# A change to a kernel

A Trainium2 kernel in raw Bass for eight cores. Each change is traced through the code before it is run; then its result is given, and at the end why.

## The inputs

From the reference program:

~~~python
kernel_name = 'mk_recurrent_d1_jaxref_1024_a8fac0'
~~~

The reference program's inputs, by name, type and shape, before any split over the cores:

~~~text
L0_attn_hidden_states: float32 [16, 2048, 1024]
L0_attn_x0_mu: float32 [1024]
L0_attn_x0_w: float32 [160, 1024]
L0_attn_x2_w: float32 [1024, 160]
L0_attn_x_bias: float32 [5, 1024]
L0_attn_r_w: float32 [512, 1024]
L0_attn_w_w1: float32 [64, 1024]
L0_attn_w_w2: float32 [512, 64]
L0_attn_w_b2: float32 [512]
L0_attn_k_w: float32 [512, 1024]
L0_attn_v_w: float32 [1024, 1024]
L0_attn_g_w: float32 [1024, 1024]
L0_attn_bonus: float32 [4, 128]
L0_attn_gn_w: float32 [1024]
L0_attn_gn_b: float32 [1024]
L0_attn_o_w: float32 [1024, 1024]
L0_ffn_w_gate: int32 [3072, 1024]
L0_ffn_w_up: int32 [3072, 1024]
L0_ffn_w_down: int32 [1024, 3072]
~~~

## The kernel

This version passes the check below. Parts that the changes do not touch are left out, as marked.

~~~python
import numpy as np
import concourse.bass as bass
import concourse.mybir as mybir
from concourse.bass_utils import run_bass_kernel_spmd
F32 = mybir.dt.float32
BF16 = mybir.dt.bfloat16
I32 = mybir.dt.int32
U8 = mybir.dt.uint8
AF = mybir.ActivationFunctionType
ALU = mybir.AluOpType
AX = mybir.AxisListType
B, L, D = 16, 2048, 1024
NCORES = 8
SPC = B // NCORES
T = 512
NMT = L // T
NST = T // 128
TH = T // 2
NC = D // 128
KD, VD, NH, DK, DV, CH = 512, 1024, 4, 128, 256, 32
GLR, LR, HHID = 64, 32, 3072
NHC = HHID // 128
EPS = 1e-5
INV127 = 1.0 / 127.0
NCH = T // CH
W33 = NCH * 33
def host_consts():
    t = np.arange(128)
    sel = np.tile((t[:, None] < t[None, :]).astype(np.uint8), (1, NH))
    ident = np.zeros((128, 64), np.int32)
    ident[t, t // 2] = np.where(t % 2, 0x3F800000, 0x3F80)
    return {"c_ident": ident, "c_sel": sel}
IR, IW, IK, IV, IG = 0, 1, 2, 3, 4
X0_ORDER = [IR, IK, IV, IG, IW]
def host_weights(inp):
    d = {}
    def lhsT_tiles(w):
        o, i = w.shape
        return np.ascontiguousarray(w.T.reshape(i // 128, 128, o).transpose(1, 0, 2))
    def halves(w):
        return np.stack([lhsT_tiles(w[0:512]), lhsT_tiles(w[512:1024])])
# ... lines 42 to 67 left out
    wd = np.asarray(inp["L0_ffn_w_down"])
    gu = np.stack([wg.reshape(NHC, 128, NC, 128).transpose(0, 3, 2, 1),
                   wu.reshape(NHC, 128, NC, 128).transpose(0, 3, 2, 1)], axis=2)
    d["w_gu"] = np.ascontiguousarray(gu)
    d["w_fd"] = np.ascontiguousarray(
        wd.T.reshape(NHC, 128, 2, 512).transpose(2, 1, 0, 3))
    return d
WSHAPES = {
# ... lines 76 to 82 left out
    "w_x0mu": ([128, NC], F32),
    "w_gu": ([NHC, 128, 2, NC, 128], I32), "w_fd": ([2, 128, NHC, 512], I32),
    "c_ident": ([128, 64], I32), "c_sel": ([128, NH * 128], U8),
}
N_MT = SPC * NMT
LAST = N_MT - 1
NGU = 6
RING = ["r", "k", "v0", "v1", "g0", "g1", "o0", "o1"]
LAST_CAST_GU = [3 if h < 4 else 2 + (h + h // 4) % 4 for h in range(NHC)]
LAST_CAST_RING = [3, 3, 3, 3, 4, 4, 1, 1]
LAST_CAST_WD = [[0, 0, 0, 0], [0, 0, 0, 0]]
LAST_CAST = 5
MIX_POS = {IW: 0, IR: 1, IK: 2, IV: 3, IG: 4}
XIN_SLOT = {IW: 0, IR: 1, IK: 0, IV: 1, IG: 0}
def tally(uses):
    casts = plain = kept = 0
    for i, last in uses:
        if i <= last:
            casts += 1
            kept += i == last
        else:
            plain += 1
    return casts, plain, kept
def gu_counts(it, hc):
    return tally([(i, LAST_CAST_GU[h]) for i in range(it + 1)
                  for h in range(hc % NGU, NHC, NGU) if (i, h) <= (it, hc)])
def ring_counts(it, j):
    return tally([(i, LAST_CAST_RING[h]) for i in range(it + 1)
                  for h in range(j % 4, 8, 4) if (i, h) <= (it, j)])
def wd_counts(it, half, g):
    return tally([(i, LAST_CAST_WD[h][g]) for i in range(it + 1)
                  for h in range(2) if (i, h) <= (it, half)])
def build_program():
    nc = bass.Bass("TRN2", target_bir_lowering=False,
                   dynamic_dma_scratch_size=8192)
    x_d = nc.dram_tensor("x", [SPC, L, D], F32, kind="ExternalInput").ap()
    out_d = nc.dram_tensor("out", [SPC, L, D], F32, kind="ExternalOutput").ap()
    wdr = {n: nc.dram_tensor(n, shp, dt, kind="ExternalInput").ap()
           for n, (shp, dt) in WSHAPES.items()}
    kept_gu = nc.dram_tensor("kept_gu", [NHC, 128, 2, NC, 128], BF16).ap()
    kept_ring = nc.dram_tensor("kept_ring", [8, 128, NC, 512], BF16).ap()
    kept_wd = nc.dram_tensor("kept_wd", [2, 4, 128, 6, 512], BF16).ap()
    ring_src = [wdr["w_r"], wdr["w_k"], wdr["w_v"][0], wdr["w_v"][1],
                wdr["w_g"][0], wdr["w_g"][1], wdr["w_o"][0], wdr["w_o"][1]]
    A = nc.alloc_sbuf_tensor
# ... lines 128 to 140 left out
    sb_smask = A("sb_smask", [128, W33], BF16)
    sb_wd = A("sb_wd", [128, NHC, 512], BF16)
    sb_gu = A("sb_gu", [128, NGU, 2, NC, 128], BF16)
    sb_hall = A("sb_hall", [128, NHC, T], BF16)
    sb_xnT = A("sb_xnT", [128, NC, T], BF16)
    sb_dT = A("sb_dT", [128, NC, T], BF16)
    sb_xin = A("sb_xin", [128, 2, NC, T], BF16)
    sb_v = A("sb_v", [128, NST, VD], BF16)
    sb_gate = A("sb_gate", [128, NST, VD], BF16)
    sb_q = A("sb_q", [128, NH, T], BF16)
# ... lines 151 to 161 left out
    sb_ogT = A("sb_ogT", [128, NC, 128], BF16)
# ... lines 163 to 181 left out
    xnt = [dT_f[:, 3072:4096], sb_x5[:].rearrange("p s t -> p (s t)")]
# ... lines 183 to 205 left out
    PB = [nc.alloc_psum_tensor("PB%d" % i, [128, 512], F32) for i in range(8)]
    GB = [PB[0], PB[2]]
    UB = [PB[1], PB[3]]
    PM = PB[4:8]
# ... lines 210 to 216 left out
    def S(name):
        if name not in sems:
            sems[name] = nc.alloc_semaphore(name)
        return sems[name]
# ... lines 221 to 234 left out
    (a_stat, a_x5, a_silu, a_h1, a_q, a_k, a_we, a_exE, a_exI, a_exS, a_dd,
     a_v, a_g, a_D, a_ksT, a_ogT) = (S("a_" + n) for n in (
         "stat", "x5", "silu", "h1", "q", "k", "we", "exE", "exI", "exS", "dd",
         "v", "g", "D", "ksT", "ogT"))
    (v_init, v_xnt, v_xnT, v_xin0, v_mx, v_xin, v_h, v_qk, v_dg, v_scan, v_suf,
     v_fac, v_S, v_o, v_sel, v_bn, v_og, v_sg, v_out) = (
         S("v_" + n) for n in (
             "init", "xnt", "xnT", "xin0", "mx", "xin", "h", "qk", "dg", "scan",
             "suf", "fac", "S", "o", "sel", "bn", "og", "sg", "out"))
    (t_xn, t_gu, t_x0, t_mx, t_w1, t_r, t_k, t_w2, t_dg, t_v, t_g, t_mt, t_ks,
     t_o, t_ow, t_wd, t_D, t_og, t_O) = (S("t_" + n) for n in (
         "xn", "gu", "x0", "mx", "w1", "r", "k", "w2", "dg", "v", "g", "mt",
         "ks", "o", "ow", "wd", "D", "og", "O"))
    p_ln, p_gn, p_mean, p_msq, p_var, p_ve = (
        S("p_" + n) for n in ("ln", "gn", "mean", "msq", "var", "ve"))
    d_rep = {n: S("d_rep%d" % n) for n in (IR, IK, IV, IG)}
    d_xp = [S("d_xp0"), S("d_xp1")]
    p_init, v_lbn = S("p_init"), S("v_lbn")
    d_sel, v_ones, t_gnb, a_gnb, a_wx = (S("d_sel"), S("v_ones"), S("t_gnb"), S("a_gnb"), S("a_wx"))
    with nc.Block() as pre:
        first_x = d_x + d_xp
        all_sems = [s_ for s_ in sems.values() if s_ not in first_x + [d_id]]
        n_sp = len(all_sems) // 10
        @pre.sync
        def _(e):
            for j in range(NST):
                e.sem_clear(first_x[j])
                e.dma_start(x_first[j], x_d[0, j * 128:(j + 1) * 128, :]
                            ).then_inc(first_x[j], 16)
            for s_ in all_sems[:n_sp]:
                e.sem_clear(s_)
        @pre.gpsimd
        def _(e):
            for s_ in all_sems[n_sp::4]:
                e.sem_clear(s_)
        @pre.scalar
        def _(e):
            e.sem_clear(d_id)
            e.dma_start(sb_id[:].bitcast(I32), wdr["c_ident"]).then_inc(d_id, 16)
            for s_ in all_sems[n_sp + 1::4]:
                e.sem_clear(s_)
        @pre.vector
        def _(e):
            for s_ in all_sems[n_sp + 2::4]:
                e.sem_clear(s_)
        @pre.tensor
        def _(e):
            for s_ in all_sems[n_sp + 3::4]:
                e.sem_clear(s_)
    def tok(it, t):
        s, m = divmod(it, NMT)
        return s, slice(m * T + t * 128, m * T + (t + 1) * 128)
    def out_banks(it, t):
        return PB[2:4] if it == LAST and t == 2 else P_o
    def d_unit(u):
        return (u % 4, u // 4)
    def sync_program(e):
        def load_x(it, j):
            n = 4 * it + j
            s, ts = tok(it, j)
            if j < 2:
                e.wait_ge(t_v, 8 * it)
            else:
                e.wait_ge(v_xnt, n - 1)
            e.dma_start(x_ln[j % 2], x_d[s, ts, :]).then_inc(d_x[j % 2], 16)
        def load_res(it, t):
            s, ts = tok(it, t)
            if t < 2:
                e.wait_ge(t_g, 8 * (it + 1))
            else:
                e.wait_ge(t_D, 8 * it + 5)
            e.dma_start(res[t], x_d[s, ts, :]).then_inc(d_res[t], 16)
        def store_out(it, t):
            s, ts = tok(it, t)
            e.wait_ge(v_out, 4 * it + t + 1)
            if it == LAST and t == 3:
                e.dma_start(out_d[s, ts, 0:512], res[t][:, 0:512]
                            ).then_inc(d_out[t], 16)
                e.wait_ge(v_out, 4 * it + t + 2)
                e.dma_start(out_d[s, ts, 512:1024], res[t][:, 512:1024]
                            ).then_inc(d_out[t], 16)
                return
            e.dma_start(out_d[s, ts, :], res[t]).then_inc(d_out[t], 16)
        def replicate_x5(it, n):
            if n == IG:
                e.wait_ge(t_mx, 10 * it + 2 * MIX_POS[IR] + 2)
            else:
                e.wait_ge(a_x5, it + 1)
            for j in range(4):
                e.dma_start(x5_rep[n][32 * j:32 * j + 32, :], x5_src[n]
                            ).then_inc(d_rep[n], 16)
        def keep_gu(it, hc):
            if it != LAST_CAST_GU[hc]:
                return
            e.wait_ge(d_gu[hc % NGU], 16 * gu_counts(it, hc)[0])
            e.dma_start(kept_gu[hc], sb_gu[:, hc % NGU]
                        ).then_inc(k_gu[hc % NGU], 16)
        def keep_ring(it, j):
            if it != LAST_CAST_RING[j]:
                return
            e.wait_ge(d_ring[j % 4], 32 * ring_counts(it, j)[0])
            e.dma_start(kept_ring[j], sb_ring[:, j % 4]
                        ).then_inc(k_ring[j % 4], 16)
        def keep_wd(it, half, g):
            if it != LAST_CAST_WD[half][g]:
                return
            e.wait_ge(d_wd[g], 32 * wd_counts(it, half, g)[0])
            e.dma_start(kept_wd[half, g], sb_wd[:, 6 * g:6 * g + 6, :]
                        ).then_inc(k_wd[g], 16)
        e.dma_start(sb_sel[:], wdr["c_sel"]).then_inc(d_sel, 16)
        for it in range(N_MT):
            nxt = it + 1 < N_MT
            keep_gu(it, 4)
            keep_gu(it, 5)
            replicate_x5(it, IR)
            replicate_x5(it, IK)
            replicate_x5(it, IV)
            for hc in range(6, 9):
                keep_gu(it, hc)
            replicate_x5(it, IG)
            keep_gu(it, 9)
            keep_ring(it, 2)
            for hc in range(10, 13):
                keep_gu(it, hc)
            keep_ring(it, 3)
            for hc in range(13, 17):
                keep_gu(it, hc)
            keep_ring(it, 4)
            for hc in range(17, 22):
                keep_gu(it, hc)
            if nxt:
                load_x(it + 1, 0)
                load_x(it + 1, 1)
            keep_ring(it, 5)
            keep_gu(it, 22)
            keep_gu(it, 23)
            load_res(it, 0)
            load_res(it, 1)
            if nxt:
                load_x(it + 1, 2)
            for g in range(4):
                keep_wd(it, 0, g)
            if nxt:
                load_x(it + 1, 3)
            keep_ring(it, 6)
            keep_ring(it, 7)
            if nxt:
                for hc in range(4):
                    keep_gu(it + 1, hc)
            load_res(it, 2)
            load_res(it, 3)
            store_out(it, 0)
            for g in range(4):
                keep_wd(it, 1, g)
            store_out(it, 1)
            if nxt:
                keep_ring(it + 1, 0)
                keep_ring(it + 1, 1)
            store_out(it, 2)
            store_out(it, 3)
        for t in range(NST):
            e.wait_ge(d_out[t], 16 * (N_MT + t // 3))
    def pool_program(e):
        def cast_gu(it, hc):
            if it > LAST_CAST_GU[hc]:
                return
            n = it * NHC + hc
            sl = hc % NGU
            if n >= NGU:
                e.wait_ge(t_gu, n - NGU + 1)
                kept = gu_counts(*divmod(n - NGU, NHC))[2]
                if kept:
                    e.wait_ge(k_gu[sl], 16 * kept)
            e.dma_start(sb_gu[:, sl], wdr["w_gu"][hc],
                        max_dma_last_dim=8192).then_inc(d_gu[sl], 16)
        def cast_ring(it, j, p):
# ... lines 411 to 419 left out
            elif j < 4 and it:
                e.wait_ge(t_O, 4 * it)
            elif j == 4:
                e.wait_ge(t_r, it + 1)
# ... lines 424 to 453 left out
        def ln_rstd(it, j):
# ... lines 455 to 466 left out
            e.wait_ge(a_stat, stats)
            e.wait_ge(v_xnt, n - 3)
            e.tensor_scalar(out=lr[:, 0:1], in0=st[:, 0:1], scalar1=1.0 / D,
                            scalar2=None, op0=ALU.mult)
# ... lines 471 to 482 left out
        def gn_rstd(it, t):
            n = 4 * it + t
            e.wait_ge(v_bn, n + 1)
            if n:
                e.wait_ge(v_og, n)
            e.tensor_scalar(out=sb_ve[:], in0=sb_mv[:, :, 1], scalar1=EPS,
                            scalar2=None, op0=ALU.add).then_inc(p_ve, 1)
            e.wait_ge(p_ve, n + 1)
            e.tensor_tensor(out=sb_rs[:], in0=sb_ve[:], in1=sb_mh[:],
                            op=ALU.pow).then_inc(p_gn, 1)
# ... lines 493 to 544 left out
        for it in range(N_MT):
# ... lines 546 to 582 left out
    def scalar_program(e):
        def load_gu(it, hc):
            if it >= N_MT or it <= LAST_CAST_GU[hc]:
                return
            sl = hc % NGU
            kept = gu_counts(it, hc)[2]
            if it <= LAST_CAST + 1:
                e.wait_ge(k_gu[sl], 16 * kept)
            e.dma_start(sb_gu[:, sl], kept_gu[hc]).then_inc(l_gu[sl], 16)
        def load_ring(it, j):
            if it >= N_MT or it <= LAST_CAST_RING[j]:
                return
            sl = j % 4
            kept = ring_counts(it, j)[2]
            if it <= LAST_CAST + 1:
                e.wait_ge(k_ring[sl], 16 * kept)
            e.dma_start(sb_ring[:, sl], kept_ring[j]).then_inc(l_ring[sl], 16)
        def load_wd(it, half, g):
            if it >= N_MT or it <= LAST_CAST_WD[half][g]:
                return
            k = 2 * it + half
            if g < 3:
                e.wait_ge(t_wd, 3 * (k - 1) + g + 1)
            if it <= LAST_CAST + 1:
                e.wait_ge(k_wd[g], 16 * wd_counts(it, half, g)[2])
            e.dma_start(sb_wd[:, 6 * g:6 * g + 6, :], kept_wd[half, g]
                        ).then_inc(l_wd[g], 16)
        def ln_stat(it, j):
            n = 4 * it + j
            src = x_ln[j % 2]
            e.wait_ge(d_x[j % 2], 16 * (n // 2))
            e.wait_ge(p_ln, n - 3)
            e.wait_ge(v_h, NHC * it)
            e.drain()
            e.activation(out=junk, in_=src, func=AF.Copy,
                         bias=0.0, scale=1.0, accum_out=sb_ls[:, j, 0:1])
            e.drain()
            e.activation(out=junk, in_=src, func=AF.Square,
                         accum_out=sb_ls[:, j, 1:2]).then_inc(a_stat, 1)
        def silu_gu(it, hc):
            p = hc % 2
            n = it * NHC + hc
            e.wait_ge(t_gu, n + 1)
            if n >= 2:
                e.wait_ge(v_h, n - 1)
            e.activation(out=sb_scr[:, p, :], in_=GB[p][:], func=AF.Silu,
                         bias=0.0, scale=INV127).then_inc(a_silu, 1)
            load_gu(*divmod(n + NGU, NHC))
        def silu_down(it, u):
            t, half = d_unit(u)
            e.wait_ge(t_D, 8 * it + u + 1)
            if u == 0 and it:
                e.wait_ge(v_sg, 4 * it)
            e.activation(out=gff[:, t * D + half * 512:t * D + half * 512 + 512],
                         in_=PB[u % 2][:], func=AF.Silu, bias=0.0, scale=INV127
                         ).then_inc(a_D, 1)
        def copy_ksT(it, t):
            e.wait_ge(t_ks, 4 * it + t + 1)
            e.activation(out=sb_ksT[:].rearrange("p h t -> p (h t)"),
                         in_=P_tr[:, 0:512], func=AF.Copy, bias=0.0, scale=1.0
                         ).then_inc(a_ksT, 1)
        def copy_ogT(it, t):
            n = 4 * it + t
            e.wait_ge(t_og, n + 1)
            if n:
                e.wait_ge(t_O, n)
            e.activation(out=sb_ogT[:].rearrange("p c t -> p (c t)"), in_=P_og,
                         func=AF.Copy, bias=0.0, scale=1.0).then_inc(a_ogT, 1)
        def decay_exps(it):
            for h in range(NH):
                e.wait_ge(t_w2, 4 * it + h + 1)
                if h == 0:
                    e.wait_ge(v_init, 1)
                    if it:
                        e.wait_ge(v_sg, 4 * it)
                e.activation(out=sb_wc[:, h, :, 1:33],
# ... lines 659 to 684 left out
        for j in range(NST):
            e.wait_ge(t_xn, j + 1)
            e.activation(out=sb_xnT[:, :, j * 128:(j + 1) * 128],
                         in_=P_first[j % 2].rearrange("p (c t) -> p c t", c=NC),
                         func=AF.Copy, bias=0.0, scale=1.0).then_inc(v_xnT, 1)
        def copy_gn(k):
            dst = (sb_gnw, sb_gnb)[k // 2][:]
            e.wait_ge(t_gnb, k + 1)
            e.activation(out=dst[:, 512 * (k % 2):512 * (k % 2) + 512],
                         in_=PM[k % 2][:], func=AF.Copy, bias=0.0, scale=1.0
                         ).then_inc(a_gnb, 1)
# ... lines 696 to 706 left out
        for it in range(N_MT):
# ... lines 708 to 777 left out
            for t in range(NST):
# ... lines 779 to 786 left out
                if t == 1:
# ... lines 788 to 790 left out
                    load_wd(it, 1, 2)
                elif t == 2:
                    copy_ogT(it, 1)
                silu_down(it, 2 * t + 1)
                if t == 1:
                    load_wd(it, 1, 3)
            if nxt:
                copy_ogT(it, 2)
                silu_gu(it + 1, 0)
                copy_ogT(it, 3)
                silu_gu(it + 1, 1)
    def vector_program(e):
        def make_h(it, hc):
            p = hc % 2
            n = it * NHC + hc
            e.wait_ge(a_silu, n + 1)
            if hc == 0 and it:
                e.wait_ge(t_D, 8 * it)
            e.scalar_tensor_tensor(out=sb_hall[:, hc, :], in0=UB[p][:],
                                   scalar=INV127, in1=sb_scr[:, p, :],
                                   op0=ALU.mult, op1=ALU.mult).then_inc(v_h, 1)
        def ln_xnt(it, j):
            n = 4 * it + j
            e.wait_ge(p_ln, n + 1)
            if n >= 2:
                e.wait_ge(t_xn, n - 1)
            e.tensor_scalar(out=xnt[j % 2],
                            in0=x_ln[j % 2] if it else x_first[j],
                            scalar1=sb_lr[:, j, 0:1], op0=ALU.subtract,
                            scalar2=sb_lr[:, j, 4:5], op1=ALU.mult
                            ).then_inc(v_xnt, 1)
        def copy_xnT(it, j):
            n = 4 * it + j
            e.wait_ge(t_xn, n + 1)
            if j == 0 and it:
                e.wait_ge(t_gu, NHC * it)
            e.tensor_copy(out=sb_xnT[:, :, j * 128:(j + 1) * 128],
                          in_=P_tr.rearrange("p (c t) -> p c t", c=NC)
                          ).then_inc(v_xnT, 1)
        def shift_and_xin0(it):
            if it and it % NMT == 0:
                e.wait_ge(t_ow, 4 * it)
                e.memset(sb_stash[:], 0.0)
                e.memset(sb_S[:].rearrange("p h v -> p (h v)"), 0.0)
                e.memset(sb_Sb[:].rearrange("p h v -> p (h v)"), 0.0)
            if it == 0:
                e.wait_ge(d_cst, 32)
                e.wait_ge(v_xnT, 4)
            e.drain()
            e.tensor_tensor(out=sb_dT[:, :, 0:1], in0=sb_stash[:],
                            in1=sb_xnT[:, :, 0:1], op=ALU.subtract)
            e.tensor_tensor(out=sb_dT[:, :, 1:T], in0=sb_xnT[:, :, 0:T - 1],
                            in1=sb_xnT[:, :, 1:T], op=ALU.subtract)
            e.drain()
            e.tensor_copy(out=sb_stash[:], in_=sb_xnT[:, :, T - 1:T])
            for c in range(NC):
                e.tensor_scalar(out=sb_xin[:, 1, c, :], in0=sb_dT[:, c, :],
                                scalar1=sb_x0mu[:, c:c + 1], scalar2=None,
                                op0=ALU.mult)
            e.drain()
            e.tensor_tensor(out=sb_xin[:, 1], in0=sb_xin[:, 1], in1=sb_xnT[:],
                            op=ALU.add).then_inc(v_xin0, 1)
        def mix_half(it, n, half):
# ... lines 854 to 856 left out
            if half == 0:
                if n == IW:
                    if it:
                        e.wait_ge(t_g, 8 * it)
                        e.wait_ge(d_out[0], 16 * it)
                        e.wait_ge(d_out[1], 16 * it)
                elif n == IR:
                    e.wait_ge(t_x0, it + 1)
                elif n == IK:
                    e.wait_ge(t_w1, it + 1)
                elif n == IV:
                    e.wait_ge(t_r, it + 1)
                else:
                    e.wait_ge(t_k, it + 1)
            for j in range(4):
# ... lines 872 to 876 left out
        def mix_sum(it, n):
            p = XIN_SLOT[n]
            e.drain()
            e.tensor_tensor(out=sb_xin[:, p], in0=sb_xin[:, p], in1=sb_xnT[:],
                            op=ALU.add).then_inc(v_xin, 1)
        def bcast(g):
            return g.unsqueeze(2).broadcast_to([128, NH * NCH, CH])
        def chunks(x):
            return x[:].rearrange("p h (c j) -> p (h c) j", j=CH)
        def flat(x):
            return x[:].rearrange("p h t -> p (h t)")
        def qk_product(it):
            e.wait_ge(a_q, 4 * it + 4)
            e.wait_ge(a_k, 4 * it + 4)
            if it:
                e.wait_ge(t_mt, 4 * it)
            e.tensor_tensor(out=flat(sb_x64), in0=flat(sb_q), in1=flat(sb_k),
                            op=ALU.mult).then_inc(v_qk, 1)
        def clear_pads(it):
            e.memset(sb_wc[:, :, :, 0:1], 0.0)
        def copy_diag(it):
            e.wait_ge(t_dg, it + 1)
            e.tensor_copy(out=sb_diag[:], in_=PM[3][:, 0:16]).then_inc(v_dg, 1)
        def factors(it):
            for h in range(NH):
                e.wait_ge(a_we, 4 * it + h + 1)
                w1d = sb_wc[:, h].rearrange("p c j -> p (c j)")
                e.tensor_tensor_scan(out=w1d, data0=sb_smask[:], data1=w1d,
                                     initial=0.0, op0=ALU.mult, op1=ALU.add
                                     ).then_inc(v_scan, 1)
            e.drain()
            if it:
                e.wait_ge(t_og, 4 * it)
            for h in range(NH):
                e.tensor_tensor(out=suf[:, h], in0=sb_wc[:, h, :, 1:33],
                                in1=sb_wc[:, h, :, 32:33].broadcast_to(
                                    [128, NCH, 32]),
                                op=ALU.subtract).then_inc(v_suf, 1)
            e.wait_ge(a_exE, 4 * it + 4)
            e.tensor_tensor(out=flat(sb_q), in0=flat(sb_q), in1=flat(sb_qt),
                            op=ALU.mult)
            e.wait_ge(a_exI, 4 * it + 4)
            e.tensor_tensor(out=flat(sb_ke), in0=flat(sb_ke), in1=flat(sb_k),
                            op=ALU.mult)
            e.wait_ge(a_dd, it + 1)
# ... lines 922 to 943 left out
            def half_blocks(x, half):
                return x[:].rearrange("p h (b f j) -> p (h b) f j", f=2, j=64
                                      )[:, :, half, :].rearrange(
                                          "p b (c j) -> p b c j", j=CH)
# ... lines 948 to 960 left out
        def select_scores(it, t):
            e.wait_ge(t_mt, 4 * it + t + 1)
            if it == 0 and t == 0:
                e.wait_ge(d_sel, 16)
            e.copy_predicated(out=sb_mt[:].rearrange("p h t -> p (h t)"),
                              mask=sb_sel[:], data=P_mt[:]).then_inc(v_sel, 1)
        def update_state(it, t):
            e.wait_ge(t_ow, 4 * it + t + 1)
            for h in range(NH):
                e.scalar_tensor_tensor(
                    out=sb_S[:, h, :], in0=sb_S[:, h, :],
                    scalar=sb_GS[:, 4 * h + t:4 * h + t + 1],
                    in1=P_w[h // 2][:, 256 * (h % 2):256 * (h % 2) + 256],
                    op0=ALU.mult, op1=ALU.add)
            e.drain()
            e.tensor_copy(out=sb_Sb[:].rearrange("p h v -> p (h v)"),
                          in_=sb_S[:].rearrange("p h v -> p (h v)")
                          ).then_inc(v_S, 1)
        def evac_o(it, t):
            for h in range(NH):
                if h % 2 == 0:
                    e.wait_ge(t_o, 8 * it + 2 * t + h // 2 + 1)
                i = e.scalar_tensor_tensor(
                    out=o_sb[:, 256 * h:256 * h + 256],
                    in0=sb_v[:, t, 256 * h:256 * h + 256],
                    scalar=sb_diag[:, 4 * t + h:4 * t + h + 1],
                    in1=P_o[h // 2][:, 256 * (h % 2):256 * (h % 2) + 256],
                    op0=ALU.mult, op1=ALU.add)
                if h % 2:
                    i.then_inc(v_o, 1)
        def group_stats(it, t):
            e.drain()
            for h in range(NH):
                e.bn_stats(out=sb_bs[:, h, :], in_=o_sb[:, 256 * h:256 * h + 256])
            e.drain()
            for h in range(NH):
                i = e.bn_aggr(out=sb_mv[:, h, :], in_=sb_bs[:, h, :])
            i.then_inc(v_bn, 1)
        def group_norm(it, t):
# ... lines 1000 to 1014 left out
            e.tensor_tensor(out=sb_gate[:, t, :], in0=z_sb, in1=sb_gate[:, t, :],
                            op=ALU.mult).then_inc(v_og, 1)
        def output(it, t):
            if t >= 2:
                e.drain()
            po = out_banks(it, t)
            if it == LAST and t == 3:
                e.wait_ge(a_D, 8 * it + 8)
                e.wait_ge(d_res[t], 16 * (it + 1))
                for half in range(2):
                    hs = slice(512 * half, 512 * half + 512)
                    e.wait_ge(t_O, 4 * it + t + 1 + half)
                    e.tensor_tensor(
                        out=sg_sb[:, hs], in0=po[half][:],
# ... lines 1029 to 1034 left out
                return
            e.wait_ge(t_O, 4 * it + t + 1)
            e.wait_ge(a_D, 8 * it + 5 + t)
            for half in range(2):
# ... lines 1039 to 1050 left out
        def first_stat(j):
            e.wait_ge(d_x[j] if j < 2 else d_xp[j - 2], 16)
            e.bn_stats(out=sb_bs[:, 2 * (j % 2), :], in_=x_first[j][:, 0:512])
            e.bn_stats(out=sb_bs[:, 2 * (j % 2) + 1, :],
                       in_=x_first[j][:, 512:1024])
            e.drain()
            e.bn_aggr(out=sb_lr[:, j, 0:2],
                      in_=sb_bs[:, 2 * (j % 2):2 * (j % 2) + 2, :].rearrange(
                          "p a b -> p (a b)")).then_inc(v_lbn, 1)
# ... lines 1060 to 1081 left out
        for it in range(N_MT):
# ... lines 1083 to 1117 left out
            make_h(it, 20)
            mix_half(it, IG, 1)
            mix_sum(it, IG)
            make_h(it, 21)
            make_h(it, 22)
            make_h(it, 23)
            if nxt:
                ln_xnt(it + 1, 0)
            select_scores(it, 0)
            for t in range(NST):
                evac_o(it, t)
                update_state(it, t)
                if nxt:
                    copy_xnT(it + 1, t)
                group_stats(it, t)
                if t < 3:
                    select_scores(it, t + 1)
                if nxt and t < 3:
                    ln_xnt(it + 1, t + 1)
                group_norm(it, t)
                if t >= 2:
                    output(it, t - 2)
            if nxt:
                shift_and_xin0(it + 1)
                make_h(it + 1, 0)
            output(it, 2)
            if nxt:
                make_h(it + 1, 1)
            output(it, 3)
    def tensor_program(e):
        def warm(k):
            for _ in range(k):
                e.matmul(PM[0][:, 0:128], sb_id[:], sb_id[:], start=True,
                         stop=True)
        def xn_transpose(it, j):
            n = 4 * it + j
            e.wait_ge(v_xnt, n + 1)
            if it:
                e.wait_ge(a_ksT, 4 * (it - 1) + j + 1)
            elif j >= 2:
                e.wait_ge(v_xnT, n - 1)
            dst = P_tr if it else P_first[j % 2]
            for c in range(NC):
                i = e.transpose(dst[:, c * 128:(c + 1) * 128],
                                xnt[j % 2][:, c * 128:(c + 1) * 128], sb_id[:])
            i.then_inc(t_xn, 1)
        def gate_up(it, hc):
            p = hc % 2
            n = it * NHC + hc
            sl = n % NGU
            casts, plain, _ = gu_counts(it, hc)
            if it <= LAST_CAST_GU[hc]:
                e.wait_ge(d_gu[sl], 16 * casts)
            else:
                e.wait_ge(l_gu[sl], 16 * plain)
            if hc < 2:
                e.wait_ge(v_xnT, 4 * (it + 1))
                if it:
                    e.wait_ge(a_D, 8 * it - 1)
                    e.wait_ge(v_sel, 4 * it)
            else:
                e.wait_ge(v_h, n - 1)
            for c in range(NC):
                e.matmul(GB[p][:], sb_gu[:, sl, 0, c, :], sb_xnT[:, c, :],
                         start=(c == 0), stop=(c == NC - 1))
            if hc == 0 and it:
                e.wait_ge(a_D, 8 * it)
            for c in range(NC):
                i = e.matmul(UB[p][:], sb_gu[:, sl, 1, c, :], sb_xnT[:, c, :],
                             start=(c == 0), stop=(c == NC - 1))
            i.then_inc(t_gu, 1)
        def wait_ring(it, j):
            casts, plain, _ = ring_counts(it, j)
            if it <= LAST_CAST_RING[j]:
                e.wait_ge(d_ring[j % 4], 32 * casts)
            else:
                e.wait_ge(l_ring[j % 4], 16 * plain)
        def wait_wd(it, half, g):
            casts, plain, _ = wd_counts(it, half, g)
            if it <= LAST_CAST_WD[half][g]:
                e.wait_ge(d_wd[g], 32 * casts)
            else:
                e.wait_ge(l_wd[g], 16 * plain)
        def mix_round(it, n, half):
            if half:
                e.wait_ge(v_mx, 40 * it + 8 * MIX_POS[n] + 4)
            elif n != IW:
                e.wait_ge(d_rep[n], 64 * (it + 1))
            for j in range(4):
# ... lines 1207 to 1214 left out
        def wait_xin(it, n):
            e.wait_ge(v_xin, 5 * it + MIX_POS[n] + 1)
        def scores(it, t):
            if t == 0:
                e.wait_ge(v_fac, it + 1)
                e.wait_ge(v_h, NHC * (it + 1))
            else:
                e.wait_ge(v_sel, 4 * it + t)
            b = 128 * t
            for h in range(NH):
                o0 = 128 * h
                for c in range(4):
                    q0 = b + 32 * c
                    e.matmul(P_mt[32 * c:32 * c + 32, o0 + 32 * c:o0 + 32 * c + 32],
                             sb_ke[:, h, q0:q0 + 32], sb_q[:, h, q0:q0 + 32],
                             start=True, stop=True, tile_position=(0, 32 * c),
                             skip_group_check=True)
                for c in range(2):
                    q0 = b + 32 * c
                    e.matmul(P_mt[32 * c:32 * c + 32, o0 + 64:o0 + 128],
                             sb_x64[:, h, q0:q0 + 32],
                             sb_x64[:, h, b + 64:b + 128],
                             start=True, stop=True, tile_position=(0, 32 * c),
                             skip_group_check=True)
                for c in (2, 0):
                    q0 = b + 32 * c
                    i = e.matmul(P_mt[32 * c:32 * c + 32,
                                      o0 + 32 * c + 32:o0 + 32 * c + 64],
                                 sb_k[:, h, q0:q0 + 32],
                                 sb_q[:, h, q0 + 32:q0 + 64],
                                 start=True, stop=True, tile_position=(0, 32 * c),
                                 skip_group_check=True)
            i.then_inc(t_mt, 1)
        def ks_transpose(it, t):
            if t == 0:
                e.wait_ge(v_h, NHC * (it + 1))
            elif it + 1 < N_MT:
                e.wait_ge(v_xnT, 4 * (it + 1) + t)
            else:
                e.wait_ge(a_ksT, 4 * it + t)
            for h in range(NH):
                i = e.transpose(P_tr[:, h * 128:(h + 1) * 128],
                                sb_ks[:, h, 128 * t:128 * t + 128], sb_id[:])
            i.then_inc(t_ks, 1)
        def out_and_kv(it, t):
            e.wait_ge(v_sel, 4 * it + t + 1)
            e.wait_ge(a_ksT, 4 * it + t + 1)
            if t:
                e.wait_ge(v_S, 4 * it + t)
                e.wait_ge(v_o, 8 * it + 2 * t)
                if t == 3:
                    e.wait_ge(v_sg, 4 * it + 1)
            for h in range(NH):
                po = P_o[h // 2][:, 256 * (h % 2):256 * (h % 2) + 256]
                vv = sb_v[:, t, h * 256:(h + 1) * 256]
                if t == 0:
                    e.wait_ge(a_g, 8 * it + 5 + h // 2)
                e.matmul(po, sb_mt[:, h, :], vv, start=True, stop=False,
                         skip_group_check=True)
                i = e.matmul(po, sb_qt[:, h, 128 * t:128 * t + 128],
                             sb_Sb[:, h, :], start=False, stop=True,
                             skip_group_check=True)
                if h % 2:
                    i.then_inc(t_o, 1)
            if t >= 2:
                e.wait_ge(a_ogT, 4 * it + t - 1)
            for h in range(NH):
                pw = P_w[h // 2][:, 256 * (h % 2):256 * (h % 2) + 256]
                if t == 0:
                    e.wait_ge(a_g, 8 * it + 7 + h // 2)
                i = e.matmul(pw, sb_ksT[:, h, :],
                             sb_v[:, t, h * 256:(h + 1) * 256],
                             start=True, stop=True, skip_group_check=True)
            i.then_inc(t_ow, 1)
        def down_first(it, u):
            t, half = d_unit(u)
            if u >= 2:
                e.wait_ge(a_D, 8 * it + u - 1)
            for hc in range(12):
                if hc % 6 == 0 and t == 0:
                    wait_wd(it, half, hc // 6)
                i = e.matmul(PB[u % 2][:], sb_hall[:, hc, 128 * t:128 * t + 128],
                             sb_wd[:, hc, :], start=(hc == 0), stop=False,
                             skip_group_check=True)
                if t == 3 and hc % 6 == 5:
                    i.then_inc(t_wd, 1)
        def down_second(it, u):
            t, half = d_unit(u)
            for hc in range(12, NHC):
                if hc % 6 == 0 and t == 0:
                    wait_wd(it, half, hc // 6)
                i = e.matmul(PB[u % 2][:], sb_hall[:, hc, 128 * t:128 * t + 128],
                             sb_wd[:, hc, :], start=False, stop=(hc == NHC - 1),
                             skip_group_check=True)
                if t == 3 and hc == 17:
                    i.then_inc(t_wd, 1)
            i.then_inc(t_D, 1)
        def og_transpose(it, t):
            s = min(t + 1, 3)
            e.wait_ge(v_og, 4 * it + t + 1)
            e.wait_ge(v_S, 4 * it + s + 1)
            if t == 3 or (it == LAST and t == 2):
                e.wait_ge(a_ogT, 4 * it + t)
            for c in range(NC):
                i = e.transpose(P_og[:, c * 128:(c + 1) * 128],
                                sb_gate[:, t, c * 128:(c + 1) * 128], sb_id[:])
            i.then_inc(t_og, 1)
        def out_proj(it, t):
            po = out_banks(it, t)
            e.wait_ge(a_ogT, 4 * it + t + 1)
            if it == LAST and t == 2:
                e.wait_ge(a_ksT, 4 * it + 4)
                e.wait_ge(v_sel, 4 * it + 4)
            elif it == LAST and t == 3:
                e.wait_ge(v_sg, 4 * it + 2)
            elif t >= 2:
                e.wait_ge(v_sg, 4 * it + t)
            for half in range(2):
                wait_ring(it, 6 + half)
                e.wait_ge(v_o, 8 * it + 2 * min(t + 2, 3) + half + 1)
                for c in range(NC):
                    i = e.matmul(po[half][:], sb_ogT[:, c, :],
                                 sb_ring[:, 2 + half, c, :], start=(c == 0),
                                 stop=(c == NC - 1), skip_group_check=True)
                if it == LAST and t == 3 and half == 0:
                    i.then_inc(t_O, 1)
            i.then_inc(t_O, 1)
        e.wait_ge(d_id, 16)
        for j in range(NST):
            warm((36, 10, 6, 6)[j])
            xn_transpose(0, j)
        warm(8)
        def spread_gn(k):
            if k:
                e.wait_ge(a_gnb, k)
            for j in range(2):
                e.matmul(PM[j][:], gn_ones, gn_rows[:, k + j, :], start=True,
                         stop=True).then_inc(t_gnb, 1)
        gate_up(0, 0)
        e.wait_ge(v_ones, 1)
        e.wait_ge(d_gn, 16)
        spread_gn(0)
        gate_up(0, 1)
        spread_gn(2)
        for it in range(N_MT):
            nxt = it + 1 < N_MT
            e.wait_ge(v_xin0, it + 1)
            if it == 0:
                e.wait_ge(d_x0w, 16)
                e.wait_ge(a_wx, 1)
            else:
                e.wait_ge(a_ogT, 4 * it)
            for c in range(NC):
                e.matmul(PM[2][:], sb_wx0[:, c, 0:128], sb_xin[:, 1, c, :],
                         start=(c == 0), stop=(c == NC - 1))
            for c in range(NC):
                for s in range(2):
                    i = e.matmul(PM[3][64 * s:64 * s + 64, 0:TH],
                                 sb_wxw[:, c, :, :].rearrange("p a r -> p (a r)"),
                                 sb_xin[:, 1, c, TH * s:TH * s + TH],
                                 start=(c == 0), stop=(c == NC - 1),
                                 tile_position=(0, 64 * s),
                                 skip_group_check=True)
            i.then_inc(t_x0, 1)
            gate_up(it, 2)
            e.wait_ge(a_x5, it + 1)
            if it == 0:
                e.wait_ge(d_x2w, 32)
            else:
                e.wait_ge(v_sg, 4 * it)
            mix_round(it, IW, 0)
# ... lines 1386 to 1482 left out
                    ks_transpose(it, 0)
                for t in range(NST):
                    if half == 1:
                        e.wait_ge(a_g, 8 * it + t + 1)
                    for c in range(NC):
                        i = e.matmul(PM[t][:],
                                     sb_xin[:, 0, c, 128 * t:128 * t + 128],
                                     sb_ring[:, half, c, :], start=(c == 0),
                                     stop=(c == NC - 1))
                    i.then_inc(t_g, 1)
            for t in range(NST):
                out_and_kv(it, t)
                if nxt:
                    xn_transpose(it + 1, t)
                if t < 3:
                    scores(it, t + 1)
                if t >= 2:
                    out_proj(it, t - 2)
                down_first(it, 2 * t)
                down_second(it, 2 * t)
                if t < 3:
                    ks_transpose(it, t + 1)
                if t == 3 and not nxt:
                    og_transpose(it, 2)
                down_first(it, 2 * t + 1)
                if t in (1, 2):
                    og_transpose(it, t - 1)
                if t == 3 and not nxt:
                    out_proj(it, 2)
                    og_transpose(it, 3)
                down_second(it, 2 * t + 1)
            if nxt:
                og_transpose(it, 2)
                gate_up(it + 1, 0)
# ... lines 1517 to 1545 left out
~~~

## The check

Each version is built for the chip and then run in the instruction-level simulator with its race detector on. The run must end, and the outputs must be finite and agree with the reference within bounds. A version can fail by a data race, a semaphore race, a deadlock, NaN or inf, wrong values, a read of memory that it has not written, or a refusal by the build. The simulator fills memory that was never written with NaN and refuses most reads of bytes that still belong to an earlier tile.

## Change 1, to the kernel above

~~~diff
--- before.py
+++ after.py
@@ -92,6 +92,7 @@
 LAST_CAST_RING = [3, 3, 3, 3, 4, 4, 1, 1]
 LAST_CAST_WD = [[0, 0, 0, 0], [0, 0, 0, 0]]
 LAST_CAST = 5
+XB0 = 4
 MIX_POS = {IW: 0, IR: 1, IK: 2, IV: 3, IG: 4}
 XIN_SLOT = {IW: 0, IR: 1, IK: 0, IV: 1, IG: 0}
 def tally(uses):
@@ -112,6 +113,16 @@
 def wd_counts(it, half, g):
     return tally([(i, LAST_CAST_WD[h][g]) for i in range(it + 1)
                   for h in range(2) if (i, h) <= (it, half)])
+def by_dma(it):
+    return it >= XB0
+def xn_pe(n):
+    return min(n, 4 * (XB0 + 1))
+def xn_dma(n):
+    return 16 * (n - xn_pe(n))
+def og_pe(n):
+    return min(n, 4 * XB0) + max(0, n - (4 * LAST + 2))
+def og_dma(n):
+    return 16 * (n - og_pe(n))
 def build_program():
     nc = bass.Bass("TRN2", target_bir_lowering=False,
                    dynamic_dma_scratch_size=8192)
@@ -249,6 +260,7 @@
         S("p_" + n) for n in ("ln", "gn", "mean", "msq", "var", "ve"))
     d_rep = {n: S("d_rep%d" % n) for n in (IR, IK, IV, IG)}
     d_xp = [S("d_xp0"), S("d_xp1")]
+    d_xt, d_og = S("d_xt"), S("d_og")
     p_init, v_lbn = S("p_init"), S("v_lbn")
     d_sel, v_ones, t_gnb, a_gnb, a_wx = (S("d_sel"), S("v_ones"), S("t_gnb"), S("a_gnb"), S("a_wx"))
     with nc.Block() as pre:
@@ -284,6 +296,22 @@
     def tok(it, t):
         s, m = divmod(it, NMT)
         return s, slice(m * T + t * 128, m * T + (t + 1) * 128)
+    def og_by_dma(it, t):
+        return by_dma(it) and not (it == LAST and t >= 2)
+    def ogT(it, t):
+        if og_by_dma(it, t) and t % 2:
+            return sb_q[:].rearrange("p h t -> p (h t)")[:, 0:1024].rearrange(
+                "p (c t) -> p c t", c=NC)
+        return sb_ogT[:]
+    def wait_xn_blocks(e, n):
+        if xn_dma(n):
+            e.wait_ge(d_xt, xn_dma(n))
+        else:
+            e.wait_ge(v_xnT, n)
+    def wait_og_blocks(e, n):
+        if og_dma(n):
+            e.wait_ge(d_og, og_dma(n))
+        e.wait_ge(a_ogT, og_pe(n))
     def out_banks(it, t):
         return PB[2:4] if it == LAST and t == 2 else P_o
     def d_unit(u):
@@ -341,6 +369,54 @@
             e.wait_ge(d_wd[g], 32 * wd_counts(it, half, g)[0])
             e.dma_start(kept_wd[half, g], sb_wd[:, 6 * g:6 * g + 6, :]
                         ).then_inc(k_wd[g], 16)
+        def transpose_xn(it, j):
+            n = 4 * it + j
+            e.wait_ge(v_xnt, n + 1)
+            if j == 0:
+                e.wait_ge(t_gu, NHC * it)
+                e.wait_ge(v_xin, 5 * it)
+            e.dma_start_transpose(sb_xnT[:, :, 128 * j:128 * j + 128],
+                                  xnt[j % 2]).then_inc(d_xt, 16)
+        def transpose_og(it, t):
+            if not og_by_dma(it, t):
+                return
+            e.wait_ge(v_og, 4 * it + t + 1)
+            if t % 2:
+                e.wait_ge(t_mt, 4 * it + 4)
+                e.wait_ge(t_O, 4 * it + t - 1)
+            else:
+                e.wait_ge(t_O, 4 * it + max(t - 1, 0))
+            e.dma_start_transpose(ogT(it, t), sb_gate[:, t, :]
+                                  ).then_inc(d_og, 16)
+        def late_loop(it):
+            nxt = it + 1 < N_MT
+            if nxt:
+                load_x(it + 1, 2)
+                transpose_xn(it + 1, 0)
+            load_res(it, 0)
+            load_res(it, 1)
+            if nxt:
+                load_x(it + 1, 3)
+                transpose_xn(it + 1, 1)
+            transpose_og(it, 0)
+            if nxt:
+                transpose_xn(it + 1, 2)
+            transpose_og(it, 1)
+            if nxt:
+                transpose_xn(it + 1, 3)
+            load_res(it, 2)
+            load_res(it, 3)
+            store_out(it, 0)
+            transpose_og(it, 2)
+            store_out(it, 1)
+            transpose_og(it, 3)
+            if nxt:
+                for hc in range(4):
+                    keep_gu(it + 1, hc)
+                keep_ring(it + 1, 0)
+                keep_ring(it + 1, 1)
+            store_out(it, 2)
+            store_out(it, 3)
         e.dma_start(sb_sel[:], wdr["c_sel"]).then_inc(d_sel, 16)
         for it in range(N_MT):
             nxt = it + 1 < N_MT
@@ -368,6 +444,9 @@
             keep_ring(it, 5)
             keep_gu(it, 22)
             keep_gu(it, 23)
+            if by_dma(it):
+                late_loop(it)
+                continue
             load_res(it, 0)
             load_res(it, 1)
             if nxt:
@@ -643,7 +722,9 @@
                          ).then_inc(a_ksT, 1)
         def copy_ogT(it, t):
             n = 4 * it + t
-            e.wait_ge(t_og, n + 1)
+            if og_by_dma(it, t):
+                return
+            e.wait_ge(t_og, og_pe(n + 1))
             if n:
                 e.wait_ge(t_O, n)
             e.activation(out=sb_ogT[:].rearrange("p c t -> p (c t)"), in_=P_og,
@@ -813,7 +894,10 @@
             n = 4 * it + j
             e.wait_ge(p_ln, n + 1)
             if n >= 2:
-                e.wait_ge(t_xn, n - 1)
+                if xn_dma(n - 1):
+                    e.wait_ge(d_xt, xn_dma(n - 1))
+                else:
+                    e.wait_ge(t_xn, n - 1)
             e.tensor_scalar(out=xnt[j % 2],
                             in0=x_ln[j % 2] if it else x_first[j],
                             scalar1=sb_lr[:, j, 0:1], op0=ALU.subtract,
@@ -836,6 +920,8 @@
             if it == 0:
                 e.wait_ge(d_cst, 32)
                 e.wait_ge(v_xnT, 4)
+            elif by_dma(it - 1):
+                wait_xn_blocks(e, 4 * (it + 1))
             e.drain()
             e.tensor_tensor(out=sb_dT[:, :, 0:1], in0=sb_stash[:],
                             in1=sb_xnT[:, :, 0:1], op=ALU.subtract)
@@ -906,7 +992,9 @@
                                      ).then_inc(v_scan, 1)
             e.drain()
             if it:
-                e.wait_ge(t_og, 4 * it)
+                e.wait_ge(t_og, og_pe(4 * it))
+                if og_dma(4 * it):
+                    e.wait_ge(d_og, og_dma(4 * it))
             for h in range(NH):
                 e.tensor_tensor(out=suf[:, h], in0=sb_wc[:, h, :, 1:33],
                                 in1=sb_wc[:, h, :, 32:33].broadcast_to(
@@ -1127,7 +1215,7 @@
             for t in range(NST):
                 evac_o(it, t)
                 update_state(it, t)
-                if nxt:
+                if nxt and not by_dma(it):
                     copy_xnT(it + 1, t)
                 group_stats(it, t)
                 if t < 3:
@@ -1171,7 +1259,7 @@
             else:
                 e.wait_ge(l_gu[sl], 16 * plain)
             if hc < 2:
-                e.wait_ge(v_xnT, 4 * (it + 1))
+                wait_xn_blocks(e, 4 * (it + 1))
                 if it:
                     e.wait_ge(a_D, 8 * it - 1)
                     e.wait_ge(v_sel, 4 * it)
@@ -1248,7 +1336,7 @@
         def ks_transpose(it, t):
             if t == 0:
                 e.wait_ge(v_h, NHC * (it + 1))
-            elif it + 1 < N_MT:
+            elif it + 1 < N_MT and not by_dma(it):
                 e.wait_ge(v_xnT, 4 * (it + 1) + t)
             else:
                 e.wait_ge(a_ksT, 4 * it + t)
@@ -1277,7 +1365,7 @@
                 if h % 2:
                     i.then_inc(t_o, 1)
             if t >= 2:
-                e.wait_ge(a_ogT, 4 * it + t - 1)
+                wait_og_blocks(e, 4 * it + t - 1)
             for h in range(NH):
                 pw = P_w[h // 2][:, 256 * (h % 2):256 * (h % 2) + 256]
                 if t == 0:
@@ -1310,18 +1398,20 @@
                     i.then_inc(t_wd, 1)
             i.then_inc(t_D, 1)
         def og_transpose(it, t):
+            if og_by_dma(it, t):
+                return
             s = min(t + 1, 3)
             e.wait_ge(v_og, 4 * it + t + 1)
             e.wait_ge(v_S, 4 * it + s + 1)
             if t == 3 or (it == LAST and t == 2):
-                e.wait_ge(a_ogT, 4 * it + t)
+                e.wait_ge(a_ogT, og_pe(4 * it + t))
             for c in range(NC):
                 i = e.transpose(P_og[:, c * 128:(c + 1) * 128],
                                 sb_gate[:, t, c * 128:(c + 1) * 128], sb_id[:])
             i.then_inc(t_og, 1)
         def out_proj(it, t):
             po = out_banks(it, t)
-            e.wait_ge(a_ogT, 4 * it + t + 1)
+            wait_og_blocks(e, 4 * it + t + 1)
             if it == LAST and t == 2:
                 e.wait_ge(a_ksT, 4 * it + 4)
                 e.wait_ge(v_sel, 4 * it + 4)
@@ -1333,7 +1423,7 @@
                 wait_ring(it, 6 + half)
                 e.wait_ge(v_o, 8 * it + 2 * min(t + 2, 3) + half + 1)
                 for c in range(NC):
-                    i = e.matmul(po[half][:], sb_ogT[:, c, :],
+                    i = e.matmul(po[half][:], ogT(it, t)[:, c, :],
                                  sb_ring[:, 2 + half, c, :], start=(c == 0),
                                  stop=(c == NC - 1), skip_group_check=True)
                 if it == LAST and t == 3 and half == 0:
@@ -1363,7 +1453,8 @@
                 e.wait_ge(d_x0w, 16)
                 e.wait_ge(a_wx, 1)
             else:
-                e.wait_ge(a_ogT, 4 * it)
+                e.wait_ge(a_ogT, og_pe(4 * it))
+                e.wait_ge(v_S, 4 * it)
             for c in range(NC):
                 e.matmul(PM[2][:], sb_wx0[:, c, 0:128], sb_xin[:, 1, c, :],
                          start=(c == 0), stop=(c == NC - 1))
@@ -1492,7 +1583,7 @@
                     i.then_inc(t_g, 1)
             for t in range(NST):
                 out_and_kv(it, t)
-                if nxt:
+                if nxt and not by_dma(it):
                     xn_transpose(it + 1, t)
                 if t < 3:
                     scores(it, t + 1)
~~~

### Trace

1. The diff, in order.
- `XB0 = 4`, `by_dma`, `xn_pe`/`xn_dma`, `og_pe`/`og_dma`: count splits between PE and DMA transposes.
- New semaphores `d_xt`, `d_og`, one each.
- `og_by_dma`, `ogT` (odd tiles go into the first 1024 columns of `sb_q`), `wait_xn_blocks`, `wait_og_blocks`.
- SP: `transpose_xn`, `transpose_og`, and `late_loop`, which replaces the tail from it = 4.
- ScalarE: `copy_ogT` returns early for DMA tiles.
- VectorE: waits of `ln_xnt`, `shift_and_xin0`, `factors`; `copy_xnT` is dropped from it = 4.
- PE: waits of `gate_up`, `ks_transpose`, `out_and_kv`, `og_transpose`, `out_proj`, x0 projection; `xn_transpose` is dropped from it = 4.

2. Counts. N_MT = 2·4 = 8, so LAST = 7. PE transposes xn for iterations 0 to 4, tiles 0 to 19; `xn_pe` caps at 4·5 = 20. The first DMA tile is n = 20, after which `xn_dma(21)` = 16. The last is n = 31, giving 192. For og, `og_pe(n)` caps at 16 and adds n − 30: tiles 0 to 15 and 30, 31 use PE. `og_pe(31)` = 17, `og_pe(32)` = 18, `og_dma(30)` = 224. `copy_ogT(7,2)` waits `t_og` 17, matching the 17th PE transpose. The counts agree.

3. Dropped keeps in `late_loop`. `keep_wd` acts at it = 0 only and `keep_ring` 6, 7 at it = 1, so their absence from it = 4 is harmless. Ring 4 and 5 have last cast 4, and their keeps stand before the branch. Gu 0 to 3 have last cast 3, so their calls are empty here. Nothing is lost.

4. Is `sb_xnT` overwritten too early? `transpose_xn(it+1, 0)` waits `t_gu` ≥ 24·(it+1) and `v_xin` ≥ 5·(it+1). All gate/up matmuls and mix sums of the old tile are done. VectorE's earlier stash and shift reads precede those mix sums, with drains between. Readers of the new tile wait all four blocks: `wait_xn_blocks(e, 4*(it+1))` in `gate_up` and in `shift_and_xin0`. Closed for the data at full counts.

5. Does dropping the PE xn transposes leave `P_tr` unguarded? `ks_transpose(it,t)` for t ≥ 1 now waits `a_ksT` ≥ 4·it+t, so the previous ks copy has read the bank. At it = 4, t = 0, `v_h` ≥ 120 comes after gate/up of it = 4, which waited `v_xnT` 20. Closed.

6. Is `sb_q` free for odd og tiles? `transpose_og(it,1)` waits `t_mt` ≥ 4·it+4, so all four score groups have read `sb_q`; `out_and_kv` reads `sb_qt`. Tile 3 waits `t_O` ≥ 4·it+2, so `out_proj(it,1)` is done with the slot. Tile 2 waits `t_O` ≥ 4·it+1 for `sb_ogT`. The next write of `sb_q` by ScalarE is in lines left out. `P_og` banks: the x0 projection gains `v_S` ≥ 4·it in place of the removed PE og transpose's wait. `factors` waits `d_og` for all four tiles before `suf`. No fault is seen in these.

7. Deadlock on SP? For it = 4, `transpose_og(4,0)` stands behind `transpose_xn(5,1)`, which needs `ln_xnt(5,1)`, issued on VectorE at the end of t = 0 once scores 1 exist. `transpose_og(4,1)` stands behind xn tile 2, needing VectorE at t = 1, and `t_mt` 20, given by PE at t = 2 after `out_and_kv(4,2)`, which needs only og tile 0. `transpose_og(4,2)` stands behind `store_out(4,0)`, output at VectorE t = 2, whose `t_O` 17 comes from PE at t = 2. PE at t = 3 needs og tile 1, already issued. No cycle in printed lines.

8. Operands. The DMA transpose is issued from SP, with bf16 data, 128 partitions and SBUF destinations. The Trainium skill's DMA page allows that form (HWDGE, 2-byte, SBUF destination), and all transposes are on one SP stream, so the two-stream corruption does not apply. The builder's handling of a three-dimensional destination is not shown.

9. Can `d_xt` be met by the wrong DMA? Every xn transpose increments the same semaphore, and `ln_xnt` waits at intermediate values. Take iteration 5, written during it = 4.
- `ln_xnt(5,0)`, n = 20: `xn_dma(19)` = 0, so it uses `t_xn`.
- `ln_xnt(5,1)`, n = 21: `xn_dma(20)` = 0, again `t_xn`.
- SP issues tile 20 when `v_xnt` ≥ 21 and its other waits hold, tile 21 when `v_xnt` ≥ 22. Between the two, `load_res` waits `t_g` and `load_x(5,3)` waits `v_xnt` ≥ 22. None waits for `d_xt`.
- `ln_xnt(5,2)`, n = 22, waits `d_xt` ≥ `xn_dma(21)` = 16 before it overwrites `xnt[0]`, which tile 20's DMA reads.

Tiles 20 and 21 may therefore both be in flight when the wait asks for 16. The Trainium skill's DMA page says a DMA's 16 increments come from engines that finish independently, that completion is not FIFO per issuing engine, and that two DMAs in flight on one semaphore can fill an intermediate count. Part of tile 20's increments plus part of tile 21's can reach 16 while tile 20 is unfinished.

10. Does another path order tile 20 before tile 21? Tile 21's data depend on `ln_xnt(5,1)`, which waits `p_ln` and `t_xn`, not `d_xt`. PE's `gate_up(5,0)` waits `d_xt` 64 only later. `v_xnt` counts VectorE writes, not DMA reads. The first wait on `d_xt` anywhere printed is `ln_xnt(5,2)` itself. Nothing printed separates them. The same holds for tiles 21 and 22: `ln_xnt(5,3)` waits 32, while tile 22 is released by `v_xnt` ≥ 23, which implies only that the ambiguous count of 16 was seen.

11. `d_og`, same question. og tiles 0 and 1 are ordered: tile 1 waits `t_mt` ≥ 4·it+4, and scores 3 come on PE after `out_and_kv(it,2)`, which waited `d_og` for tile 0. For tiles 1 and 2, tile 2 waits `v_og` ≥ 4·it+3 and `t_O` ≥ 4·it+1, after `t_D` ≥ 8·it+5 and `v_out` ≥ 4·it+1. All of these arise from PE and VectorE work at t = 2. The PE wait for tile 1 is in `out_and_kv(it,3)`, later. So at it = 4 the wait `d_og` ≥ 32 can see increments from tile 1 and from tile 2 together. This is a second place of the same kind.

12. Contrast with the other in-flight loads: `d_x` is split by `j % 2`, with each reload gated by the consumer, and `d_rep` is waited only at the total of its four DMAs. The new semaphores are split by neither slot nor tile.

13. Weighing. Buffers, counts, banks and queue order hold in printed lines. The remaining fault is the shared semaphore with partial waits: first `d_xt` ≥ 16 in `ln_xnt(5,2)`, then `d_og` ≥ 32 at PE. Its data consequence, overwriting `xnt[0]` under a running transpose, depends on timing, while the ambiguity of the wait exists by program structure. The forecast is a semaphore race; a pass remains possible if the check treats transposes on the one SP queue as finishing in order.

Verdict before the run: it fails with a semaphore race (chance of passing: 27 in 100).

### Result

The version failed with a semaphore race.

~~~text
SemaphoreRace: DVE (I-5474) waits for semaphore $224 d_xt >= 16, which can be met by SP (I-487) (incremented it to 16) and also by SP (I-495) (incremented it to 32): on hardware the wait may pass after either.
~~~

## Trying a fix

Step 9 of the trace already found this fault. DVE's wait `d_xt >= 16` is in `ln_xnt(5,2)`. SP's I-487 is tile 20's transpose and I-495 tile 21's, both adding 16 to `d_xt`. Step 11 finds the same slip in `d_og`, so both need one semaphore per slot.

~~~diff
--- before.py
+++ after.py
@@ -119,9 +119,9 @@
     return min(n, 4 * (XB0 + 1))
 def xn_dma(n):
-    return 16 * (n - xn_pe(n))
+    return n - xn_pe(n)
 def og_pe(n):
     return min(n, 4 * XB0) + max(0, n - (4 * LAST + 2))
 def og_dma(n):
-    return 16 * (n - og_pe(n))
+    return n - og_pe(n)
 def build_program():
     nc = bass.Bass("TRN2", target_bir_lowering=False,
@@ -261,5 +261,6 @@
     d_rep = {n: S("d_rep%d" % n) for n in (IR, IK, IV, IG)}
     d_xp = [S("d_xp0"), S("d_xp1")]
-    d_xt, d_og = S("d_xt"), S("d_og")
+    d_xt = [S("d_xt0"), S("d_xt1")]
+    d_og = [S("d_og0"), S("d_og1")]
     p_init, v_lbn = S("p_init"), S("v_lbn")
     d_sel, v_ones, t_gnb, a_gnb, a_wx = (S("d_sel"), S("v_ones"), S("t_gnb"), S("a_gnb"), S("a_wx"))
@@ -304,12 +305,17 @@
                 "p (c t) -> p c t", c=NC)
         return sb_ogT[:]
+    def wait_slots(e, pair, tiles):
+        for s in range(2):
+            count = (tiles + 1 - s) // 2
+            if count:
+                e.wait_ge(pair[s], 16 * count)
     def wait_xn_blocks(e, n):
         if xn_dma(n):
-            e.wait_ge(d_xt, xn_dma(n))
+            wait_slots(e, d_xt, xn_dma(n))
         else:
             e.wait_ge(v_xnT, n)
     def wait_og_blocks(e, n):
         if og_dma(n):
-            e.wait_ge(d_og, og_dma(n))
+            wait_slots(e, d_og, og_dma(n))
         e.wait_ge(a_ogT, og_pe(n))
     def out_banks(it, t):
@@ -377,5 +383,5 @@
                 e.wait_ge(v_xin, 5 * it)
             e.dma_start_transpose(sb_xnT[:, :, 128 * j:128 * j + 128],
-                                  xnt[j % 2]).then_inc(d_xt, 16)
+                                  xnt[j % 2]).then_inc(d_xt[j % 2], 16)
         def transpose_og(it, t):
             if not og_by_dma(it, t):
@@ -388,5 +394,5 @@
                 e.wait_ge(t_O, 4 * it + max(t - 1, 0))
             e.dma_start_transpose(ogT(it, t), sb_gate[:, t, :]
-                                  ).then_inc(d_og, 16)
+                                  ).then_inc(d_og[t % 2], 16)
         def late_loop(it):
             nxt = it + 1 < N_MT
@@ -896,5 +902,5 @@
             if n >= 2:
                 if xn_dma(n - 1):
-                    e.wait_ge(d_xt, xn_dma(n - 1))
+                    wait_slots(e, d_xt, xn_dma(n - 1))
                 else:
                     e.wait_ge(t_xn, n - 1)
@@ -995,5 +1001,5 @@
                 e.wait_ge(t_og, og_pe(4 * it))
                 if og_dma(4 * it):
-                    e.wait_ge(d_og, og_dma(4 * it))
+                    wait_slots(e, d_og, og_dma(4 * it))
             for h in range(NH):
                 e.tensor_tensor(out=suf[:, h], in0=sb_wc[:, h, :, 1:33],
~~~

Tile n + 2 of `d_xt` is issued only after `ln_xnt` waited for tile n of its slot. For `d_og`, `t_O` puts each issue after `out_proj` of that slot's previous tile. First DMA tiles 20 and 16 are even, so the split counts fit; og ends at 7 per slot. Two more semaphores are used. A hidden fault in left-out lines or in the transposes' values remains possible, but a pass is likelier. Chance of passing: 73 in 100.

The patched version passed the check.

The run confirms that with one semaphore per slot the race on `d_xt` is gone and no other fault of the check shows; the patched version was not run on a chip. The patch cures the fault and gives up no overlap: neighbouring transposes may still be in flight together. The `d_og` half follows from step 11 and the code, but no run tested it alone.

## Why change 1 failed

The deciding rule is on the Trainium skill's DMA page: the engines of one DMA finish independently, and two DMAs in flight can fill one count together. For a `>=` wait, an increment that it did not count is safe when it is ordered after that wait or after the increments counted.

Before the change, PE's transposes completed in program order, so a partial `t_xn` named one tile.

A chip can be harmed: 15 increments of the first transpose and one of the second also make 16, and VectorE then overwrites `xnt[0]` under the first. That outcome was not run.

The trace in hindsight. The trace's forecast was right, and steps 9 and 10 decided it.

Step 6 left the next ScalarE write of `sb_q` to unseen lines, and step 8 left the three-dimensional transpose destination open. The race report means that the kernel was built, so a refusal by the build is excluded. The patched version's pass shows no fault at either point in the simulator and settles neither for a chip.

Step 11's second place, `d_og` ≥ 32 fed by tiles 1 and 2, is not named by the message. In the patched version `d_og[t % 2]` puts those tiles on different semaphores, and tile 3 waits `t_O` ≥ 4·it + 2, after PE has waited for tile 1.

To carry over. When in-order PE transposes are replaced by DMA transposes on one semaphore, check for each partial wait whether the next DMA on that semaphore can be issued before the wait has passed. If it can, and it is not ordered after the increments counted, order it so or give the in-flight slots separate semaphores.
